# A change to a kernel

A Trainium2 kernel in Tile. Each change is traced through the code before it is run; then its result is given, and at the end why.

## The inputs

The reference program's inputs, by name, type and shape:

~~~text
x: float32 [32, 64, 128]
ctx_1024: float32 [32, 1601, 128]
mask_BxS2_ik0: int32 [32, 1601]
mask_1x1xSxS2_bk1: bool [1, 1, 64, 1601]
mask_BxSxS2_bk1: bool [32, 64, 1601]
L0_xattn_Wq: float32 [128, 128]
L0_xattn_bq: float32 [128]
L0_xattn_Wk: float32 [128, 128]
L0_xattn_bk: float32 [128]
L0_xattn_Wv: float32 [128, 128]
L0_xattn_bv: float32 [128]
L0_attn_W_to: float32 [64, 128]
L0_attn_log_decay: float32 [32]
L0_attn_frequencies: float32 [32]
L0_attn_W_from: float32 [128, 64]
L0_attn_ln1_g: float32 [128]
L0_attn_ln1_b: float32 [128]
L0_attn_ln3_g: float32 [128]
L0_attn_ln3_b: float32 [128]
L0_attn_W_ffn1: float32 [512, 128]
L0_attn_b_ffn1: float32 [512]
L0_attn_W_ffn2: float32 [128, 512]
L0_attn_b_ffn2: float32 [128]
L0_ffn_Wg: float32 [128, 16]
L0_ffn_w1: float32 [16, 128, 512]
L0_ffn_w2: float32 [16, 512, 128]
L1_xattn_Wq: float32 [128, 128]
L1_attn_W_attn: float32 [128, 256]
L1_attn_b_attn: float32 [256]
L1_attn_W_k2: float32 [128, 128]
L1_attn_b_k2: float32 [128]
L1_attn_W_proj: float32 [128, 128]
L1_attn_b_proj: float32 [128]
L1_ffn_uzman_embeddings: float32 [8, 128]
L1_ffn_W1: float32 [8, 128, 512]
L1_ffn_b1: float32 [8, 512]
L1_ffn_W2: float32 [8, 512, 128]
L1_ffn_b2: float32 [8, 128]
L1_ffn_onbellek_durumu: float32 [8]
L2_xattn_W_q: float32 [128, 128]
L2_xattn_W_k: float32 [128, 128]
L2_xattn_W_v: float32 [128, 128]
L2_xattn_W_o: float32 [128, 128]
L2_attn_W_in: float32 [512, 128]
L2_attn_conv_w: float32 [256, 1, 4]
L2_attn_conv_b: float32 [256]
L2_attn_W_x: float32 [96, 256]
L2_attn_W_dt: float32 [256, 64]
L2_attn_b_dt: float32 [256]
L2_attn_log_A: float32 [256, 16]
L2_attn_D_param: float32 [256]
L2_attn_W_out: float32 [128, 256]
L2_attn_ln_w: float32 [128]
L2_attn_ln_b: float32 [128]
L2_ffn_W_base: float32 [128, 128]
L2_ffn_b_base: float32 [128]
L2_ffn_Wd1: float32 [8, 128, 32]
L2_ffn_bd1: float32 [8, 32]
L2_ffn_Wd2: float32 [8, 32, 128]
L2_ffn_bd2: float32 [8, 128]
L2_ffn_Wa_down: float32 [8, 128, 64]
L2_ffn_ba_down: float32 [8, 64]
L2_ffn_Wa_up: float32 [8, 64, 128]
L2_ffn_ba_up: float32 [8, 128]
L3_xattn_Wq: float32 [128, 128]
L3_xattn_bq: float32 [128]
L3_xattn_Wk: float32 [128, 128]
L3_xattn_bk: float32 [128]
L3_xattn_Wv: float32 [128, 128]
L3_xattn_bv: float32 [128]
L3_attn_w_qkv: float32 [384, 128]
L3_attn_w_out: float32 [128, 128]
L3_ffn_w_gate: float32 [352, 128]
L3_ffn_w_up: float32 [352, 128]
L3_ffn_w_down: float32 [128, 352]
~~~

## The kernel

This version passes the check below. Parts that the changes do not touch are left out, as marked.

~~~python
import heapq
import math
from contextlib import ExitStack
import concourse.bass as bass
import concourse.tile as tile
from concourse import mybir
from concourse.masks import make_identity
F32 = mybir.dt.float32
F16 = mybir.dt.float16
BF16 = mybir.dt.bfloat16
I32 = mybir.dt.int32
U8 = mybir.dt.uint8
AF = mybir.ActivationFunctionType
ALU = mybir.AluOpType
AX = mybir.AxisListType
B, S, D, S2 = 32, 64, 128, 1601
NG = 4
GT = 4
KB0 = 1201
KC, NKC = 100, 4
KW = KC * NKC
NEG = -1.0e9
EPS = 1e-5
CH, NCHUNK = 128, 23
SLOT = {"L0_attn": "wbig", "L2_ffn": "wbig", "L0_xattn": "wx1", "L3_xattn": "wx1", "gates": "wgt", "L3_attn": "wgt"}
SIZES = [(64, 32), (512, 11), (1024, 6), (2048, 14), (4112, 11)]
SKEW = (4, 100, 14, 60)
def _blobs(i):
    import numpy as np
    T = lambda a: np.swapaxes(a, -1, -2)
    col = lambda v: v.reshape(-1, 128).T
    row = lambda v: np.broadcast_to(v.reshape(1, -1), (128, v.size))
    def pad(a):
        o = np.zeros((128,) + a.shape[1:], a.dtype)
        o[:a.shape[0]] = a
        return o
    chunk = lambda a: a.reshape(-1, 128, a.shape[-1]).swapaxes(0, 1)
    L = {}
    for x in ("L0_xattn", "L3_xattn"):
        L[x] = dict(WqT=T(i[x + "_Wq"]), WkT=T(i[x + "_Wk"]), Wv=i[x + "_Wv"], bq=col(i[x + "_bq"]), bk=col(i[x + "_bk"]), bv=row(i[x + "_bv"]))
    x = "L0_attn_"
    q4 = lambda a: np.tile(a, (4,) + (1,) * (a.ndim - 1))
    L["L0_attn"] = dict(w1=T(i[x + "W_ffn1"]), w2=chunk(T(i[x + "W_ffn2"])), g1=col(i[x + "ln1_g"]), b1=col(i[x + "ln1_b"]), g3=col(i[x + "ln3_g"]),
                        b3=col(i[x + "ln3_b"]), bf1=col(i[x + "b_ffn1"]), bf2=row(i[x + "b_ffn2"]), wf=np.tile(T(i[x + "W_from"]), (2, 1)),
                        wto=q4(i[x + "W_to"].reshape(2, 32, 128).swapaxes(0, 1)), ld=q4(i[x + "log_decay"].reshape(32, 1)), fr=q4(i[x + "frequencies"].reshape(32, 1)))
    x = "L1_ffn_"
    L["gates"] = dict(wg=i["L0_ffn_Wg"], wq1=i["L1_xattn_Wq"], wq1T=T(i["L1_xattn_Wq"]), emb=pad(i[x + "uzman_embeddings"]), on=row(i[x + "onbellek_durumu"]), b2=pad(i[x + "b2"]))
    x = "L1_attn_"
    L["L1_attn"] = dict(wa=i[x + "W_attn"], wk2=i[x + "W_k2"], wp=i[x + "W_proj"], ba=col(i[x + "b_attn"]), bk2=col(i[x + "b_k2"]), bp=row(i[x + "b_proj"]))
    x = "L2_xattn_"
    L["L2_xattn"] = {c: T(i[x + "W_" + c]) for c in "qkvo"}
    x = "L2_attn_"
    L["L2_attn"] = dict(win=T(i[x + "W_in"]), wx=chunk(T(i[x + "W_x"])), wdt=pad(T(i[x + "W_dt"])), wout=chunk(T(i[x + "W_out"])),
                        cw=chunk(i[x + "conv_w"].reshape(256, 4)), cb=col(i[x + "conv_b"]), bdt=col(i[x + "b_dt"]), dp=col(i[x + "D_param"]),
                        lw=col(i[x + "ln_w"]), lb=col(i[x + "ln_b"]), la=chunk(i[x + "log_A"]))
    x = "L2_ffn_"
    wd2 = np.zeros((2, 128, 4, 128), np.float32)
    for e in range(8):
        wd2[e // 4, 32 * (e % 4):32 * (e % 4) + 32, e % 4] = i[x + "Wd2"][e]
    L["L2_ffn"] = dict(wb=i[x + "W_base"], bb=row(i[x + "b_base"]), wd1=i[x + "Wd1"].swapaxes(0, 1), wd2=wd2.swapaxes(0, 1), bd1=col(i[x + "bd1"]),
                       wad=i[x + "Wa_down"].swapaxes(0, 1), bad=col(i[x + "ba_down"]), wau=chunk(i[x + "Wa_up"].reshape(512, 128)), bau=pad(i[x + "ba_up"]))
    L["L3_attn"] = dict(wqkv=T(i["L3_attn_w_qkv"]), wout=T(i["L3_attn_w_out"]))
    f = (1.0 / 10000.0 ** (np.arange(4, dtype=np.float32) / np.float32(4))).astype(np.float32)
    ang = (np.arange(S, dtype=np.float32)[None, :] * f[np.arange(D) % 4][:, None]).astype(np.float32)
    rot = np.zeros((D, D), np.float32)
    for c in range(D):
        rot[c + 4 if c % 8 < 4 else c - 4, c] = -1.0 if c % 8 < 4 else 1.0
    L["L3_attn"].update(rope=np.stack([np.cos(ang), np.sin(ang)], 1).astype(np.float32), rot=rot)
    x = "L3_ffn_"
    p352 = lambda a: np.concatenate([a, np.zeros((32, 128), a.dtype)]).reshape(3, 128, 128).swapaxes(0, 1)
    L["L3_ffn"] = dict(wg=p352(i[x + "w_gate"]), wu=p352(i[x + "w_up"]), wd=i[x + "w_down"])
    out = {}
    for k, d in L.items():
        at, n, parts = {}, 0, []
        for m, a in d.items():
            a = np.asarray(a).reshape(128, -1)
            at[m] = (n, a.shape[1])
            n += a.shape[1]
            parts.append(a)
        out[k] = (np.ascontiguousarray(np.concatenate(parts, 1)), at)
    return out
def layout(i):
# ... lines 83 to 88 left out
    E = 16
    o["moe0"] = np.concatenate([i["L0_ffn_w1"], i["L0_ffn_w2"].reshape(E, 4, 128, 128).swapaxes(1, 2).reshape(E, 128, 512)], 2)
    E = 8
    o["moe1"] = np.concatenate([i["L1_ffn_W1"], i["L1_ffn_W2"].reshape(E, 4, 128, 128).swapaxes(1, 2).reshape(E, 128, 512),
                                i["L1_ffn_b1"].reshape(E, 4, 128).swapaxes(1, 2)], 2).reshape(E * 128, 1028)
    o["bd2"] = i["L2_ffn_bd2"].reshape(1, 1024)
    return {k: np.ascontiguousarray(v) for k, v in o.items()}, {k: at for k, (_, at) in blobs.items()}
class Net:
    sizes = SIZES
    def __init__(self, ctx, tc, A, at, out):
        self.tc, self.nc, self.A, self.at, self.out = tc, tc.nc, A, at, out
        self.c = ctx.enter_context(tc.tile_pool(name="const", bufs=1))
        self.w = ctx.enter_context(tc.tile_pool(name="work", bufs=2))
        self.pp = ctx.enter_context(tc.tile_pool(name="psum", bufs=2, space=bass.MemoryType.PSUM))
        self.dr = ctx.enter_context(tc.tile_pool(name="dram", bufs=1, space=bass.MemoryType.DRAM))
        self._n = 0
        self._blob = {}
        self.free = {}
        self.done = set()
    def nm(self, s):
        self._n += 1
        return f"{s}_{self._n}"
    def ps(self, shape=(128, 512), dt=F32):
        return self.pp.tile(list(shape), dt, tag="ps", name=self.nm("ps"), bufs=6)
    def pl(self):
        return self.pp.tile([128, 512], F32, tag="pl", name=self.nm("pl"), bufs=2)
    def t(self, name, shape, dt=F32):
        n = 1
        for s in shape[1:]:
            n *= s
        n *= {F32: 4, I32: 4, F16: 2, BF16: 2, U8: 1}[dt]
        for size, bufs in self.sizes:
            if n <= size:
                el = {F32: 4, I32: 4, F16: 2, BF16: 2, U8: 1}[dt]
                return self.w.tile(list(shape), dt, tag=f"c{size}", name=self.nm(name), bufs=bufs)
        raise ValueError(name)
    def ct(self, tag, shape, dt=F32, slot=None, bufs=None):
        return self.c.tile(list(shape), dt, tag=slot or tag, name=self.nm(tag), **({"bufs": bufs} if bufs else {}))
    def mm(self, out, lhsT, rhs, start=True, stop=True, **kw):
        return self.nc.tensor.matmul(out, lhsT, rhs, start=start, stop=stop, **kw)
    def take(self, kind):
        while not self.free[kind]:
            yield 1
        return self.free[kind].pop(0)
    def give(self, kind, a):
        self.free[kind].append(a)
    def after(self, *marks):
        while not self.done.issuperset(marks):
            yield 1
    def mark(self, m):
        self.done.add(m)
        yield 0
    def blob(self, L):
        if L not in self._blob:
            a = self.A["w_" + L]
            tl = self.ct("w_" + L, list(a.shape), slot=SLOT.get(L))
            self.nc.sync.dma_start(tl, a)
            self._blob[L] = {k: tl[:, s:s + n] for k, (s, n) in self.at[L].items()}
        return self._blob[L]
    def init(self):
        nc = self.nc
        self.ident = self.ct("ident", [128, 128])
# ... lines 151 to 161 left out
    def store(self, g):
        self.nc.sync.dma_start(self.out[g * 512:(g + 1) * 512, :].rearrange("(j p) d -> p j d", p=128), self.x[g])
# ... lines 164 to 176 left out
    def center(self, x, mv, r, name="y"):
        nc = self.nc
        nb = self.t("lnnb", [128, GT])
        nc.vector.scalar_tensor_tensor(nb, mv[:, :, 0], -1.0, r, ALU.mult, ALU.mult)
        y = self.t(name, [128, GT, D])
        for j in range(GT):
            nc.scalar.activation(y[:, j, :], x[:, j, :], AF.Identity, bias=nb[:, j:j + 1], scale=r[:, j:j + 1])
        yield 1
        return y
    def ln(self, x, name="y"):
        mv, r = yield from self.stats(x)
        return (yield from self.center(x, mv, r, name=name))
    def ln2(self, x):
        nc = self.nc
        mv, r = yield from self.stats(x)
        y = yield from self.center(x, mv, r)
        q = self.t("lnq", [128, 3, GT])
        nc.vector.tensor_tensor(q[:, 0], r, r, ALU.mult)
        nc.vector.tensor_tensor(q[:, 0], q[:, 0], mv[:, :, 1], ALU.mult)
        nc.vector.tensor_scalar_add(q[:, 0], q[:, 0], EPS)
        nc.gpsimd.tensor_tensor(q[:, 1], q[:, 0], self.mhalf[:, 0:1].to_broadcast([128, GT]), ALU.pow)
        yield 1.3
        nc.vector.tensor_tensor(q[:, 2], q[:, 1], r, ALU.mult)
        return y, (yield from self.center(x, mv, q[:, 2], name="y2"))
    def tr(self, y, n=GT):
        p = self.ps()
        for j in range(n):
            self.nc.tensor.transpose(p[:, j * 128:(j + 1) * 128], y[:, j, :], self.ident)
        return p
    def yT(self, y, g=None, b=None, name="yT"):
        p = self.tr(y)
        o = self.t(name, [128, 512])
        if g is None:
            self.nc.scalar.copy(o, p)
        else:
            self.nc.scalar.activation(o, p, AF.Identity, bias=b, scale=g)
        yield 1.6
        return o
    def r3(self, a):
        return a.rearrange("p (j d) -> p j d", j=GT)
# ... lines 217 to 229 left out
    def mask0_pre(self):
        nc = self.nc
        mi = self.t("mi", [B, KW], I32)
        nc.sync.dma_start(mi, self.A["mask0"][:, KB0:KB0 + KW])
        self.mneg = self.ct("mneg", [B, KW], BF16)
        nc.vector.tensor_scalar(self.mneg, mi, 0, NEG, ALU.is_equal, ALU.mult)
        self.identb = self.ct("identb", [B, B], BF16)
        nc.vector.tensor_copy(self.identb, self.ident[0:B, 0:B])
    def mask3_pre(self):
        nc = self.nc
        self.negid = self.ct("negid", [128, 128], BF16)
        nc.vector.tensor_scalar(self.negid, self.ident, NEG, None, ALU.mult)
    def xattn1(self, L, g):
        nc, A = self.nc, self.A
# ... lines 244 to 255 left out
        nc.scalar.activation(zT, pz, AF.Identity, bias=m1[:, 128:129])
# ... lines 257 to 263 left out
        UN = self.t("UN", [128, GT, D])
        for j in range(GT):
# ... lines 266 to 284 left out
            P = self.t("P", [128, KW])
# ... lines 286 to 292 left out
            PT = self.t("PT", [KC, 512])
# ... lines 294 to 302 left out
        UT = yield from self.yT(UN)
# ... lines 304 to 308 left out
    def l0_attn_pre(self):
# ... lines 310 to 333 left out
        R = self.l0R = self.ct("l0R", [128, 128])
# ... lines 335 to 344 left out
    def l0_attn_a(self, g):
        nc = self.nc
        w = self.blob("L0_attn")
        y, y2 = yield from self.ln2(self.x[g])
        self.Y[g] = y
        hT = yield from self.yT(y2, w["g1"], w["b1"])
        o, q = 64 * (g % 2), g // 2
        if q not in self.scU:
            self.scU[q] = self.pl()
        self.mm(self.scU[q].rearrange("p (s b) -> p s b", b=8)[o:o + 64], self.wrT, hT.rearrange("p (b s) -> p s b", s=64), start=True, stop=False, skip_group_check=True)
        yield 1
    def l0_scan(self, q):
        nc = self.nc
        O = self.scO[q] = self.t("scO", [128, 8, 64])
        U = self.scU.pop(q)
        for s in range(64):
            u = U[:, 8 * s:8 * s + 8]
            if s > 0:
                self.mm(u, self.l0R, O[:, :, s - 1], start=False, stop=True, skip_group_check=True)
            nc.vector.tensor_scalar(O[:, :, s], u, 10.0, -10.0, ALU.min, ALU.max)
            yield 0.6
    def l0_attn_b(self, g):
        nc = self.nc
        w = self.blob("L0_attn")
        Y = self.Y.pop(g)
# ... lines 370 to 394 left out
    def moe_pre(self):
        nc = self.nc
        self.yd = self.dr.tile([B * S, D], F32, name=self.nm("yd"))
        self.eo = self.dr.tile([16 * 128, D], F32, name=self.nm("eo"))
        self.ydh = [self.dr.tile([B * S // 2, D], F32, name=self.nm("ydh")) for _ in range(2)]
        self.eoh = [self.dr.tile([NCHUNK * CH, D], F32, name=self.nm("eoh")) for _ in range(2)]
# ... lines 401 to 418 left out
        nc.gpsimd.iota(self.col, pattern=[[1, 128]], base=0, channel_multiplier=0, allow_small_or_imprecise_dtypes=True)
    def to_dram(self, yd, g, y):
        self.nc.sync.dma_start(yd[g * 512:(g + 1) * 512, :].rearrange("(j p) d -> p j d", p=128), y)
    def fetch(self, name, src, idx):
        r = self.t(name, [128, D])
        self.nc.gpsimd.indirect_dma_start(out=r, out_offset=None, in_=src, in_offset=bass.IndirectOffsetOnAxis(ap=idx, axis=0))
        return r
# ... lines 426 to 433 left out
        pl = self.ps()
# ... lines 435 to 438 left out
    def l0_ffn(self):
        nc, A = self.nc, self.A
        E, C, NT = 16, 128, 16
        lg, eo = self.lg, self.eo
# ... lines 443 to 445 left out
        be = lambda a: a.unsqueeze(2).to_broadcast([128, E, NT])
        g1 = self.t("gts", [128, 12, NT])
        mx, gs, gate, mw, loc, base, val, gv = (g1[:, i] for i in range(8))
# ... lines 449 to 471 left out
        inv = self.t("ginv", [128, E], I32)
# ... lines 473 to 514 left out
    def l1_xattn_pre(self):
        nc = self.nc
        w = self.blob("gates")
        p = self.ps()
        self.mm(p[:, 0:128], w["wq1"], w["wq1"])
        self.l1m = self.ct("l1m", [128, 128])
        nc.scalar.activation(self.l1m, p[:, 0:128], AF.Copy, scale=1.0 / math.sqrt(D))
        msk = self.ct("l1msk", [128, 2, 64])
        nc.gpsimd.memset(msk, 0.0)
        nc.gpsimd.affine_select(msk, msk, pattern=[[-64, 2], [-1, 64]], compare_op=ALU.is_ge, fill=-1.0e30, base=0, channel_multiplier=1)
        nc.gpsimd.affine_select(msk[:, 0], msk[:, 0], pattern=[[0, 64]], compare_op=ALU.is_ge, fill=-1.0e30, base=63, channel_multiplier=-1)
        self.l1msk = msk.rearrange("p b k -> p (b k)")
    def l1_xattn(self, g):
        nc, A = self.nc, self.A
# ... lines 529 to 550 left out
        P = self.t("P1", [128, GT, 128])
# ... lines 552 to 555 left out
        PT = yield from self.yT(P, name="PT1")
# ... lines 557 to 562 left out
        UT = yield from self.yT(un)
# ... lines 564 to 568 left out
    NK, NX, NQ, NM = 4, 5, 3, 2
    def stacks(self, nk, nk2=0):
        for kind, n, order in (("K", nk, (0, 1)), ("K2", nk2, (1, 0))):
            self.free[kind] = [self.ct("KB", [98, 4, 512], F16, slot="kslot", bufs=self.NK) for _ in range(n)]
            for a in self.free[kind]:
                for r, z in enumerate(order):
                    self.nc.sync.dma_start(a[96 + r:97 + r], self.zo[z:z + 1].unsqueeze(1).to_broadcast([1, 4, 512]))
    def heads_pre(self):
# ... lines 577 to 580 left out
        self.zo = self.dr.tile([2, 512], F16, name=self.nm("zo"))
# ... lines 582 to 620 left out
    def split(self, p, bias, n, name):
        nc = self.nc
        HL = self.t(name, [128, 2, n], F16)
        if bias is None:
            nc.scalar.copy(HL[:, 0], p)
            nc.vector.tensor_tensor(HL[:, 1], p, HL[:, 0], ALU.subtract)
        else:
            nc.scalar.activation(HL[:, 0], p, AF.Identity, bias=bias)
            nc.vector.scalar_tensor_tensor(HL[:, 1], p, bias, HL[:, 0], ALU.add, ALU.subtract)
        return HL
    def restack(self, dst, HL, n, order, dram=None):
        nc = self.nc
        if dram is None:
            dram = self.dr.tile([128, 2, n], F16, name=self.nm("hl"))
            nc.sync.dma_start(dram, HL)
        for r, k in enumerate(order):
            nc.sync.dma_start(dst[32 * r:32 * r + 32], dram[:, k, :].rearrange("(j r) t -> r j t", j=4))
    def make_q(self, p, bias=None):
        HL = self.split(p, bias, 512, "qHL")
        yield 1.5
        BQ = yield from self.take("Q")
        self.restack(BQ, HL, 512, (0, 0, 1))
        return BQ
    def heads_q(self, BQ, j):
        QX = self.t("QX", [98, 2, 4, 4, 64], F16)
        for h in range(4):
            self.nc.vector.tensor_scalar(QX[0:97, :, :, h, :], BQ[:, :, j * 128:j * 128 + 128].rearrange("p j (b q) -> p b j q", q=64), self.HM[:, h:h + 1], None, ALU.mult)
        return QX
    def make_k(self, p, bias=None, kind="K"):
        HL = self.split(p, bias, 512, "kHL")
        yield 1.5
        KB = yield from self.take(kind)
        self.restack(KB, HL, 512, (0, 1, 0))
        return KB
    def put_max(self, dst, nmx):
        nc = self.nc
        n = nmx.shape[1] * 8
        pm = self.ps([n, 128], F16)
        nc.tensor.transpose(pm, nmx.rearrange("p b u -> p (b u)"), self.identh)
        ms = self.t("ms", [n, 128], F16)
        nc.scalar.copy(ms, pm)
        nc.sync.dma_start(dst, ms)
    def hv(self, a):
        return a.rearrange("p (h d) -> p h d", d=8)
# ... lines 665 to 717 left out
    def l1_attn(self, g):
# ... lines 719 to 726 left out
        BQ = yield from self.make_q(p, w["ba"][:, 0:1])
        p = self.ps()
        self.mm(p, w["wa"][:, 128:256], yT)
        KB = yield from self.make_k(p, w["ba"][:, 1:2])
# ... lines 731 to 734 left out
        O = self.t("O1", [128, GT, D])
        QX = self.heads_q(BQ, 0)
        for j in range(GT):
# ... lines 738 to 742 left out
            VX = yield from self.take("V")
# ... lines 744 to 751 left out
            VX = yield from self.take("V")
            for i in range(2):
                nc.scalar.copy(VX[64 * i:64 * i + 64, :, 16 * i:16 * i + 8], self.hv(pe[64 * i:64 * i + 64, 0:D]))
            O2 = self.t("O1j", [128, D])
            yield from self.heads_out(Es, VX, O2, nz=self.nz)
            nc.gpsimd.tensor_add(O[:, j, :], O1, O2)
            QX = Qn
# ... lines 759 to 767 left out
    def l1_ffn_pre(self):
# ... lines 769 to 780 left out
        p = self.ps()
        nc.tensor.transpose(p[:, 0:8], emb, self.ident[0:8, 0:8])
        nc.tensor.transpose(p[:, 8:16], eb, self.ident[0:8, 0:8])
        self.ebT = self.ct("ebT", [128, 16])
        nc.vector.tensor_copy(self.ebT, p[:, 0:16])
        self.sims = {}
        self.ons = self.ct("ons", [128, 8])
        nc.vector.tensor_scalar(self.ons, w["on"], 0.1, None, ALU.mult)
# ... lines 789 to 804 left out
    def l1_ffn(self, half):
        nc, A = self.nc, self.A
        w = self.blob("gates")
        yd, eo = self.ydh[half], self.eoh[half]
        E, NT = 8, 8
        T3 = [128, NT, E]
        bt = lambda a: a.unsqueeze(2).to_broadcast(T3)
        be = lambda a: a.unsqueeze(1).to_broadcast(T3)
        pv, nrm = self.sims.pop(half)
        g1 = self.t("l1g", [128, 16, NT])
# ... lines 815 to 823 left out
        def pick(src, mm_, order, oh):
            nc.vector.tensor_tensor(k, src, bt(mm_), ALU.is_equal)
            nc.vector.tensor_tensor(k, k, be(order), ALU.mult)
            nc.vector.tensor_reduce(m, k, AX.X, ALU.max)
            nc.vector.tensor_tensor(oh, k, bt(m), ALU.is_equal)
        sim = pv[:, :, 0:8]
        nc.vector.tensor_reduce(s1, sim, AX.X, ALU.min)
        pick(sim, s1, self.asc, o1)
        nc.vector.scalar_tensor_tensor(sc, o1, -1.0e30, sc, ALU.mult, ALU.add)
# ... lines 833 to 842 left out
        pre = self.t("l1pre", [128, E, NT], F16)
        nc.vector.tensor_tensor(pre, inc, oh, ALU.subtract)
        p = self.ps()
        self.mm(p[:, 0:E * NT], self.tri, fl(oh), start=True, stop=False)
# ... lines 847 to 850 left out
        cnt = self.t("l1cnt", [128, 4, E])
        nc.vector.tensor_scalar(cnt[:, 0], p[:, 128:136], float(CH - 1), 1.0 / CH, ALU.add, ALU.mult)
        ci = self.t("l1ci", [128, E], I32)
        nc.vector.tensor_scalar(cnt[:, 0], cnt[:, 0], 0.5 - 0.5 / CH, None, ALU.subtract)
        nc.vector.tensor_copy(ci, cnt[:, 0])
        nc.vector.tensor_copy(cnt[:, 1], ci)
        nc.vector.tensor_tensor_scan(cnt[:, 2], self.onesh[:, 0:E], cnt[:, 1], 0.0, ALU.mult, ALU.add)
        nc.vector.tensor_tensor(cnt[:, 3], cnt[:, 2], cnt[:, 1], ALU.subtract)
        nc.vector.tensor_scalar(cnt[:, 3], cnt[:, 3], float(CH), None, ALU.mult)
        ps_ = self.t("l1ps", [128, E, NT])
        nc.vector.tensor_tensor(ps_, p[:, 0:E * NT].rearrange("p (e t) -> p e t", t=NT), cnt[:, 3].unsqueeze(2).to_broadcast([128, E, NT]), ALU.add)
        sl = self.t("l1sl", [128, 2, NT])
        for i, o in enumerate((oa, ob)):
# ... lines 864 to 867 left out
        NB = NCHUNK * CH // 128
# ... lines 869 to 874 left out
        for i in range(2):
            qh = self.t("l1qh", [128, NT, NB], F16)
            nc.vector.tensor_tensor(qh, self.col[:, 0:NB].unsqueeze(1).to_broadcast([128, NT, NB]), pf[:, 1, i].unsqueeze(2).to_broadcast([128, NT, NB]), ALU.is_equal)
            nc.vector.tensor_tensor(qh, qh, self.tok[:, 0:NT].unsqueeze(2).to_broadcast([128, NT, NB]), ALU.mult)
            for t in range(NT):
                hot = self.t("hot", [128, 128], F16)
                nc.vector.tensor_scalar(hot, self.col, pf[:, 0, i, t:t + 1], None, ALU.is_equal)
                self.mm(pi[:, 0:NB], hot, qh[:, t], start=i == 0 and t == 0, stop=i == 1 and t == NT - 1)
        inv = self.t("l1inv", [128, NB], I32)
        nc.vector.tensor_copy(inv, pi[:, 0:NB])
        it = self.t("l1it", [1, NCHUNK, E])
        nc.gpsimd.iota(it, pattern=[[1, NCHUNK], [0, E]], base=0, channel_multiplier=0, allow_small_or_imprecise_dtypes=True)
        nc.vector.tensor_tensor(it, it, cnt[0:1, 2].unsqueeze(1).to_broadcast([1, NCHUNK, E]), ALU.is_ge)
        ee = self.t("l1ee", [1, NCHUNK])
        nc.vector.tensor_reduce(ee, it, AX.X, ALU.add)
        nc.vector.tensor_scalar(ee, ee, float(E - 1), 128.0, ALU.min, ALU.mult)
        ei = self.t("l1ei", [1, NCHUNK], I32)
        nc.vector.tensor_copy(ei, ee)
        nc.vector.tensor_tensor(s2, s2, s1, ALU.subtract)
        nc.scalar.activation(s2, s2, AF.Exp)
        nc.vector.tensor_scalar(s1, s2, 1.0, None, ALU.add)
        nc.vector.reciprocal(wa, s1)
        nc.vector.tensor_tensor(s2, s2, wa, ALU.mult)
        nc.vector.tensor_tensor(oa, oa, bt(wa), ALU.mult)
        nc.vector.tensor_tensor(ob, ob, bt(s2), ALU.mult)
        nc.vector.tensor_tensor(oa, oa, ob, ALU.add)
        yield 20
        for c in range(NCHUNK):
            wm = self.t("mw", [128, 1028])
            r = nc.sync.value_load(ei[0:1, c:c + 1], min_val=0, max_val=(E - 1) * 128)
            nc.sync.dma_start(wm, A["moe1"][bass.ds(r, 128), :])
            xs = self.fetch("mxs", yd[:, :], inv[:, c:c + 1])
            p = self.ps()
            nc.tensor.transpose(p[:, 0:128], xs, self.ident)
            xT = self.t("mxT", [128, 128])
            nc.vector.tensor_copy(xT, p[:, 0:128])
            yield 1
            h = self.t("mh", [128, 512])
            p = self.ps()
            for f in range(4):
                self.mm(p[:, f * 128:(f + 1) * 128], wm[:, f * 128:(f + 1) * 128], xT)
                nc.scalar.activation(h[:, f * 128:(f + 1) * 128], p[:, f * 128:(f + 1) * 128], AF.Gelu, bias=wm[:, 1024 + f:1025 + f])
            yield 1
            p = self.ps()
            for f in range(4):
                self.mm(p[:, 0:128], h[:, f * 128:(f + 1) * 128], wm[:, 512 + f * 128:640 + f * 128], start=f == 0, stop=f == 3)
            if c % 2 == 0:
                o = self.t("mo", [128, 2, 128])
            nc.vector.tensor_copy(o[:, c % 2], p[:, 0:128])
            if c % 2 == 1 or c == NCHUNK - 1:
                nc.sync.dma_start(eo[(c - c % 2) * CH:(c + 1) * CH, :].rearrange("(e p) d -> p e d", p=128), o[:, 0:c % 2 + 1])
            yield 1
        for r in range(2):
            x = self.x[2 * half + r]
            pw = self.ps()
            for j in range(GT):
                nc.tensor.transpose(pw[0:8, j * 128:(j + 1) * 128], oa[:, r * GT + j, :], self.ident)
            wT = self.t("l1wT", [8, 512])
            nc.vector.tensor_copy(wT, pw[0:8, :])
            p = self.ps()
            for j in range(GT):
                self.mm(p[:, j * 128:(j + 1) * 128], wT[:, j * 128:(j + 1) * 128], w["b2"][0:8])
            nc.vector.tensor_add(x, self.r3(p), x)
            yield 1
            for j in range(GT):
                t = r * GT + j
                for i, wt in enumerate((wa, s2)):
                    q = self.fetch("mr", eo[:, :], si[:, i, t:t + 1])
                    nc.vector.scalar_tensor_tensor(x[:, j, :], q, wt[:, t:t + 1], x[:, j, :], ALU.mult, ALU.add)
                yield 2
    def l2_xattn_pre(self):
        nc, A = self.nc, self.A
# ... lines 947 to 953 left out
        mn = self.t("m1n", [1, 2])
        nc.vector.tensor_reduce(mn[:, 0:1], mu, AX.X, ALU.min)
        nc.vector.tensor_scalar(mn[:, 1:2], mn[:, 0:1], 60000.0, -60000.0, ALU.mult, ALU.add)
        nc.vector.tensor_scalar(rows[:, 0], mu, mn[:, 1:2], None, ALU.mult)
        self.krow = self.dr.tile([2, KW], F16, name="krow")
        nc.sync.dma_start(self.krow.unsqueeze(0), rows)
        self.kD = [self.dr.tile([96, 4, KW], F16, name=f"kD{b}") for b in range(B)]
        self.vD = [self.dr.tile([KC, NKC, 16, 9], F32, name=f"vD{b}") for b in range(B)]
    def l2_stacks(self):
        KX = [self.ct("KX", [98, 4, KW], F16, slot="xslot", bufs=self.NX) for _ in range(self.NX)]
        for a in KX:
            self.nc.sync.dma_start(a[96:98], self.krow.unsqueeze(1).to_broadcast([2, 4, KW]))
        self.free["X"] = KX
        self.free["L2"] = [0, 1]
    def l2_kv(self, t):
        nc, A = self.nc, self.A
# ... lines 970 to 972 left out
        HL = self.t("kxHL", [128, 2, 2, KW], F16)
        for i in range(2):
            pk = self.ps()
            self.mm(pk[:, 0:KW], w["k"], cT[:, i, :])
            nc.scalar.copy(HL[:, 0, i], pk[:, 0:KW])
            nc.vector.tensor_tensor(HL[:, 1, i], pk[:, 0:KW], HL[:, 0, i], ALU.subtract)
            yield 1
        for i in range(2):
            for r, k in enumerate((0, 1, 0)):
                nc.sync.dma_start(self.kD[2 * t + i][32 * r:32 * r + 32].rearrange("r j k -> j r k"), HL[:, k, i])
            V = self.vk[i]
            pv = self.ps()
            for c in range(NKC):
                self.mm(pv[0:KC, c * 128:(c + 1) * 128], cT[:, i, c * KC:(c + 1) * KC], w["v"])
            nc.scalar.copy(V[:, :, :, 0:8], pv[0:KC, :].rearrange("p (c h d) -> p c h d", h=16, d=8))
            nc.sync.dma_start(self.vD[2 * t + i], V)
            yield 1
    def l2_xattn(self, g):
# ... lines 991 to 999 left out
        BQ = yield from self.make_q(p)
        O = self.t("O1", [128, GT, D])
        yield 5
        kxs, vns, pos, QXs = {}, {}, {}, {}
        def loads(b):
            kx = yield from self.take("X")
            nc.sync.dma_start(kx[0:96], self.kD[8 * g + b])
            vn = self.w.tile([KC, NKC, 16, 9], F32, tag="vn", name=self.nm("vn"), bufs=self.NX)
            nc.sync.dma_start(vn, self.vD[8 * g + b])
            kxs[b], vns[b] = kx, vn
# ... lines 1010 to 1025 left out
        def stepB(b, c):
# ... lines 1027 to 1031 left out
            for z in range(2):
# ... lines 1033 to 1035 left out
                E = self.t("E", [128, 512])
                nc.scalar.activation(E[0:KC], pb[0:KC], AF.Exp, scale=sc)
                yield 0.6
                for h in range(8 * z, 8 * z + 8):
# ... lines 1040 to 1043 left out
            if i == 1 and c == NKC - 1:
                so = self.t("so2", [128, 512])
                nc.scalar.copy(so, po)
                pt = self.tr(so.rearrange("p (j t) -> p j t", j=4))
                v = pt.rearrange("p (h e) -> p h e", e=32)
                rs = self.t("rsh", [128, 16])
                nc.vector.reciprocal(rs, v[:, :, 8])
                nc.vector.tensor_tensor(self.hv(O[:, j, :]), v[:, :, 0:8], rs.unsqueeze(2).to_broadcast([128, 16, 8]), ALU.mult)
        LAG = 6
        yield from loads(0)
# ... lines 1054 to 1060 left out
        OT = yield from self.yT(O)
# ... lines 1062 to 1066 left out
    def l2_attn_pre(self):
        nc = self.nc
        w = self.blob("L2_attn")
        self.free["M"] = [0] * self.NM
        self.An = self.ct("l2A", [128, 2, 16])
        nc.scalar.activation(self.An, w["la"].rearrange("p (c n) -> p c n", c=2), AF.Exp)
        nc.vector.tensor_scalar(self.An, self.An, -1.0, None, ALU.mult)
        self.e32 = self.ct("e32", [96, 32], BF16)
        for r in range(3):
            nc.vector.tensor_copy(self.e32[32 * r:32 * r + 32], self.ident[32 * r:32 * r + 32, 32 * r:32 * r + 32])
    def l2_attn(self, g):
        nc = self.nc
        w = self.blob("L2_attn")
        wx = w["wx"].rearrange("p (c n) -> p c n", c=2)
        wout = w["wout"].rearrange("p (c n) -> p c n", c=2)
        cw = w["cw"].rearrange("p (c k) -> p c k", c=2)
        An = self.An
        x = self.x[g]
        turn = yield from self.take("M")
        y, y2 = yield from self.ln2(x)
        xnT = yield from self.yT(y2, w["lw"], w["lb"])
        nc.gpsimd.tensor_add(x, x, y)
        u = self.t("su", [128, 2, 512])
        for c in range(2):
            p = self.ps()
            self.mm(p, w["win"][:, c * 128:(c + 1) * 128], xnT)
            xp = p.rearrange("p (b s) -> p b s", s=64)
            a = self.t("cva", [128, 8, 64])
            nc.scalar.activation(a, xp, AF.Copy, scale=cw[:, c, 3:4])
            for k in range(1, 4):
                nc.vector.scalar_tensor_tensor(a[:, :, k:], xp[:, :, :64 - k], cw[:, c, 3 - k:4 - k], a[:, :, k:], ALU.mult, ALU.add)
            nc.scalar.activation(u[:, c, :], a.rearrange("p b s -> p (b s)"), AF.Silu, bias=w["cb"][:, c:c + 1])
            yield 4
        p = self.ps()
        for c in range(2):
            self.mm(p[0:96, :], wx[:, c, :], u[:, c, :], start=c == 0, stop=c == 1)
        dl = self.t("sdl", [64, 512])
        nc.scalar.copy(dl, p[0:64, :])
        st = self.t("sst", [96, 512], BF16)
        r1 = self.t("sr1", [32, 512])
        nc.scalar.copy(st[0:32], p[64:96, :])
        nc.vector.tensor_tensor(r1, p[64:96, :], st[0:32], ALU.subtract)
        nc.scalar.copy(st[32:64], r1)
        nc.vector.tensor_tensor(st[64:96], r1, st[32:64], ALU.subtract)
        yield 3
        dt = self.t("sdt", [128, 2, 512])
        e = self.t("sp1", [128, 2, 512])
        v = self.t("sp2", [128, 2, 512])
        for c in range(2):
            p = self.ps()
            self.mm(p, w["wdt"][0:64, c * 128:(c + 1) * 128], dl)
            nc.vector.tensor_scalar(e[:, c], p, w["bdt"][:, c:c + 1], 0.0, ALU.add, ALU.min)
            yield 1.5
        nc.scalar.activation(e, e, AF.Exp)
        nc.vector.tensor_scalar(v, e, 1.0, None, ALU.add)
        nc.scalar.activation(dt, v, AF.Ln)
        nc.vector.scalar_tensor_tensor(v, v, 1.0, e, ALU.subtract, ALU.subtract)
        nc.vector.tensor_tensor(dt, dt, v, ALU.subtract)
        nc.vector.tensor_scalar(dt, dt, 0.001, 0.001, ALU.add, ALU.max)
        nc.vector.tensor_scalar(dt, dt, 0.1, None, ALU.min)
        du = self.t("sdu", [128, 2, 512])
        nc.vector.tensor_tensor(du, dt, u, ALU.mult)
        nc.vector.memset(dt.rearrange("p c (b s) -> p (c b) s", s=64)[:, :, 0:1], 1.0e30)
        ya = self.t("sya", [128, 2, 512])
        for c in range(2):
            nc.vector.tensor_scalar(ya[:, c, :], u[:, c, :], w["dp"][:, c:c + 1], None, ALU.mult)
        yield 8
        b2 = lambda a: a.unsqueeze(1).to_broadcast([128, 2, 512])
        f = lambda a: a.rearrange("p c t -> p (c t)")
        for n in range(16):
            pB = self.pl()
            self.mm(pB, self.e32[:, n:n + 1].to_broadcast([96, 128]), st)
            dA = self.t("sdA", [128, 2, 512])
            for c in range(2):
                nc.scalar.activation(dA[:, c, :], dt[:, c, :], AF.Exp, scale=An[:, c, n:n + 1])
            h = self.t("sh", [128, 2, 512])
            nc.vector.tensor_tensor(h, du, b2(pB), ALU.mult)
            pC = self.pl()
            self.mm(pC, self.e32[:, 16 + n:17 + n].to_broadcast([96, 128]), st)
            nc.vector.tensor_tensor_scan(f(h), f(dA), f(h), 0.0, ALU.mult, ALU.add)
            nc.vector.tensor_tensor(h, h, b2(pC), ALU.mult)
            nc.gpsimd.tensor_tensor(ya, ya, h, ALU.add)
            yield 4
        for c in range(2):
            p = self.ps()
            self.mm(p, w["win"][:, 256 + c * 128:384 + c * 128], xnT)
            sz = self.t("sz", [128, 512])
            nc.scalar.activation(sz, p, AF.Silu)
            nc.vector.tensor_tensor(ya[:, c, :], ya[:, c, :], sz, ALU.mult)
            yield 1.5
        self.give("M", turn)
        p = self.ps()
        for j in range(GT):
            for c in range(2):
                self.mm(p[:, j * 128:(j + 1) * 128], ya[:, c, j * 128:(j + 1) * 128], wout[:, c, :], start=c == 0, stop=c == 1)
        nc.vector.tensor_add(x, self.r3(p), x)
        yield 5
    def l2_ffn_pre(self):
        nc, A = self.nc, self.A
        w = self.blob("L2_ffn")
        E = 8
        self.b2k = self.ct("l2b2k", [3, 1024], BF16)
        for i in range(2):
# ... lines 1170 to 1173 left out
            nc.vector.tensor_copy(b2s[:, 0], bd2)
            nc.vector.tensor_tensor(r1, bd2, b2s[:, 0], ALU.subtract)
            nc.vector.tensor_copy(b2s[:, 1], r1)
            nc.vector.tensor_tensor(b2s[:, 2], r1, b2s[:, 1], ALU.subtract)
            for r in range(3):
                nc.sync.dma_start(self.b2k[r:r + 1, i * 512:(i + 1) * 512], b2s[:, r, :])
# ... lines 1180 to 1187 left out
        self.es = self.ct("l2es", [E, 4, 2, 64], F16)
        nc.vector.tensor_copy(self.es.rearrange("p i e r -> p (i e) r"), self.ident[0:8, 0:8].unsqueeze(2).to_broadcast([8, 8, 64]))
    def l2_ffn(self, g):
        nc = self.nc
        w = self.blob("L2_ffn")
        E = 8
# ... lines 1194 to 1199 left out
        for i in range(2):
            p = self.ps()
            self.mm(p, w["wd1"][:, 128 * i:128 * i + 128], yT)
            nc.scalar.activation(h[:, i, :], p, AF.Relu, bias=w["bd1"][:, i:i + 1])
            yield 1
        ls = self.t("l2ls", [128, GT, E])
        for j in range(GT):
            for i in range(2):
# ... lines 1208 to 1210 left out
                df = self.t("l2df", [128, 4, 128])
                nc.vector.tensor_tensor(df, p.rearrange("p (e d) -> p e d", e=4), y[:, j, :].unsqueeze(1).to_broadcast([128, 4, 128]), ALU.subtract)
                scr = self.t("l2sc", [128, 128])
                for e in range(4):
                    nc.scalar.activation(scr, df[:, e, :], AF.Square, accum_out=ls[:, j, 4 * i + e:4 * i + e + 1])
                yield 1.2
        pl = self.ps()
# ... lines 1218 to 1220 left out
        nc.vector.tensor_copy(lt[:, 0], pl[0:8, 0:8])
        nc.tensor.transpose(pl[0:8, 16:24], lt[:, 0], self.ident[0:8, 0:8])
        m = self.t("l2m", [8, 2])
        nc.vector.tensor_copy(lt[:, 0], pl[0:8, 16:24])
        nc.vector.tensor_reduce(m[:, 0:1], lt[:, 0], AX.X, ALU.min)
        nc.vector.tensor_scalar(lt[:, 1], lt[:, 0], m[:, 0:1], None, ALU.is_equal)
        nc.vector.tensor_tensor(lt[:, 1], lt[:, 1], self.desc[0:8, 8:16], ALU.mult)
        nc.vector.tensor_reduce(m[:, 1:2], lt[:, 1], AX.X, ALU.max)
        nc.vector.tensor_scalar(lt[:, 2], lt[:, 1], m[:, 1:2], None, ALU.is_equal)
        nc.tensor.transpose(pl[0:8, 32:40], lt[:, 2], self.ident[0:8, 0:8])
        oh = self.t("l2oh", [8, 8])
        ohh = self.t("l2ohh", [8, 8], F16)
# ... lines 1233 to 1238 left out
        oht = self.t("l2oht", [8, 8, 64])
        nc.vector.tensor_copy(oht, oh.unsqueeze(2).to_broadcast([8, 8, 64]))
        yield 4
        a = []
        bs = lambda q: q.rearrange("p (b s) -> p b s", s=64)
        for i in range(4):
            p = self.ps()
            self.mm(p, w["wad"][:, 128 * i:128 * i + 128], yT)
            a.append(self.t("ffa", [128, 512]))
            nc.scalar.activation(a[i], p, AF.Relu, bias=w["bad"][:, i:i + 1])
            nc.gpsimd.tensor_tensor(bs(a[i]), bs(a[i]), mk[:, i, :].unsqueeze(2).to_broadcast([128, 8, 64]), ALU.mult)
            yield 1.2
        p = self.ps()
# ... lines 1252 to 1260 left out
    def l3_attn_pre(self):
# ... lines 1262 to 1264 left out
        for i in range(2):
            nc.tensor.transpose(pt[:, i * 128:(i + 1) * 128], w["wqkv"][:, i * 128:(i + 1) * 128], self.ident)
        wn = self.t("l3wn", [128, 256])
        nc.vector.tensor_copy(wn, pt[:, 0:256])
# ... lines 1269 to 1273 left out
    def l3_attn(self, g):
# ... lines 1275 to 1280 left out
        for i in range(2):
            r = [self.t("ra", [128, 8, 64]), self.t("rb", [128, 8, 64])]
            for z, wt in enumerate((w["wqkv"], self.l3wr)):
                q = self.ps()
                self.mm(q, wt[:, i * 128:(i + 1) * 128], yT)
                nc.vector.tensor_tensor(r[z], q.rearrange("p (b s) -> p b s", s=64), cs[:, z, :].unsqueeze(1).to_broadcast([128, 8, 64]), ALU.mult)
                yield 0.9
            nc.gpsimd.tensor_tensor(r[0], r[0], r[1], ALU.add)
            rr = r[0].rearrange("p b s -> p (b s)")
            qk.append((yield from (self.make_q if i == 0 else self.make_k)(rr)))
        pv = self.ps()
        for j in range(GT):
            self.mm(pv[:, j * 128:(j + 1) * 128], yT[:, j * 128:(j + 1) * 128], w["wqkv"][:, 256:384])
        vs = self.t("vs", [128, GT, D])
        nc.scalar.copy(vs, self.r3(pv))
        yield 4
        O = self.t("O1", [128, GT, D])
        QX = self.heads_q(qk[0], 0)
        for j in range(GT):
# ... lines 1300 to 1303 left out
            VX = yield from self.take("V")
# ... lines 1305 to 1307 left out
            QX = Qn
        self.give("Q", qk[0])
        self.give("K", qk[1])
        OT = yield from self.yT(O)
# ... lines 1312 to 1333 left out
    TIL = ((0, 128), (128, 128), (256, 96))
    def l3_ffn_pre(self):
# ... lines 1336 to 1340 left out
        N = 352
# ... lines 1342 to 1356 left out
    def l3_ffn(self, g):
        nc = self.nc
        N = 352
# ... lines 1360 to 1388 left out
def run(*gens):
    for g in gens:
        for _ in g:
            pass
def chain(*gens):
    for g in gens:
        yield from g
def merge(*pairs):
    heap = [(start, i, g) for i, (start, g) in enumerate(pairs)]
    heapq.heapify(heap)
    while heap:
        at, i, g = heapq.heappop(heap)
        for step in g:
            heapq.heappush(heap, (at + step, i, g))
            break
class General(Net):
    sizes = [(64, 24), (512, 12), (1024, 8), (2048, 12), (4112, 10), (8192, 7)]
    NK, NQ = 2, 1
    KBS = [(i * 128, min(128, S2 - i * 128)) for i in range(13)]
    KCS = [(i * 512, min(512, S2 - i * 512)) for i in range(4)]
    def spill(self):
        self.xd = self.dr.tile([B * S, D], F32, name=self.nm("xd"))
        for g in range(NG):
            self.nc.sync.dma_start(self.xd[g * 512:(g + 1) * 512, :].rearrange("(j p) d -> p j d", p=128), self.x[g])
    def fill(self):
        for g in range(NG):
            self.nc.sync.dma_start(self.x[g], self.xd[g * 512:(g + 1) * 512, :].rearrange("(j p) d -> p j d", p=128))
    def head(self, b):
        nc, A = self.nc, self.A
# ... lines 1418 to 1436 left out
    def weigh(self, P, n, vn):
        nc = self.nc
        PT = self.t("gPT", [128, 13, n])
        for c0 in range(0, 13, 4):
# ... lines 1441 to 1449 left out
    def tail(self, b, x, U, w):
        nc = self.nc
        p = self.ps()
        nc.tensor.transpose(p[:, 0:S], U, self.ident[0:S, 0:S])
        UT = self.t("gyT", [128, S])
        nc.scalar.copy(UT, p[:, 0:S])
        o = self.ps()
        self.mm(o[0:S, 0:D], UT, w)
        nc.vector.tensor_add(x, o[0:S, 0:D], x)
        nc.sync.dma_start(self.xd[bass.ds(b * S, S), :], x)
    def dense1(self, L):
        nc, A = self.nc, self.A
# ... lines 1462 to 1464 left out
        with self.tc.For_i(0, B, 1) as b:
# ... lines 1466 to 1495 left out
            U = self.t("gU", [S, D])
# ... lines 1497 to 1500 left out
    def dense_heads(self):
        nc, A = self.nc, self.A
        w = self.blob("L2_xattn")
        self.spill()
        HH = self.t("gHH", [128, 16])
# ... lines 1506 to 1513 left out
        HQ = self.ct("gHQ", [128, 16])
        nc.vector.tensor_copy(HQ, HH)
        with self.tc.For_i(0, B, 1) as b:
# ... lines 1517 to 1519 left out
            QM = self.t("gQM", [128, 16, S])
            nc.vector.tensor_tensor(QM, p[:, 0:S].unsqueeze(1).to_broadcast([128, 16, S]), HQ.unsqueeze(2).to_broadcast([128, 16, S]), ALU.mult)
            KT = self.t("gKT", [128, S2])
# ... lines 1523 to 1526 left out
            V = self.t("gV", [128, 13, D])
# ... lines 1528 to 1531 left out
            O = self.t("gO", [S, D])
# ... lines 1533 to 1555 left out
    nc, A = n.nc, n.A
# ... lines 1557 to 1568 left out
    def words(src, P, nt, at):
        m = big("um", [P, nt, 1604], U8)
        nc.vector.memset(m.bitcast(I32)[:, :, 0:1], 0x01010101)
        nc.sync.dma_start(m[:, :, 3:1604], src)
        mn = n.t("umn", [P, 2, nt])
        for i, (k0, k1) in enumerate(((0, 301), (301, 401))):
            nc.vector.tensor_reduce(mn[:, i], m.bitcast(F32)[:, :, k0:k1], AX.X, ALU.min)
        nc.vector.tensor_scalar(f[0:P, at:at + nt], mn[:, 0], one[0:P], None, ALU.is_lt)
        nc.vector.tensor_scalar(f[0:P, at + nt:at + 2 * nt], mn[:, 1], one[0:P], None, ALU.is_ge)
        return m
# ... lines 1579 to 1629 left out
def emit(tc, A, at, out, stages=range(12), force=None, skew=None):
    global SKEW
    SKEW = skew or SKEW
# ... lines 1633 to 1637 left out
        on = lambda k, f: f if k in stages else (lambda g: iter(()))
# ... lines 1639 to 1654 left out
        def first(g):
            yield from on(0, lambda g: n.xattn1("L0_xattn", g))(g)
            if 1 in stages:
                yield from n.l0_attn_a(g)
                yield from n.mark(("a", g))
                yield from n.after(("s", g // 2))
                yield from n.l0_attn_b(g)
            yield from on(2, n.l0_ffn_gate)(g)
        def scan(q):
            if 1 in stages:
                yield from n.after(("a", 2 * q), ("a", 2 * q + 1))
                yield from n.l0_scan(q)
                yield from n.mark(("s", q))
# ... lines 1668 to 1703 left out
        def mix():
            for h in range(2):
                if 5 in stages:
                    yield from n.after(("r", 2 * h), ("r", 2 * h + 1))
                    yield from n.l1_ffn(h)
                    yield from n.mark(("f", h))
            if 10 in stages:
                n.l3_attn_pre()
            yield from n.mark("p")
# ... lines 1713 to 1717 left out
def kernel(**inputs):
# ... lines 1719 to 1721 left out
    arrays, at = layout({k: np.asarray(v) for k, v in inputs.items()})
    nc = bacc.Bacc("TRN2", target_bir_lowering=False, num_devices=1)
    A, named = {}, {}
    for k, a in arrays.items():
        named[f"in_{k}"] = a
        A[k] = nc.dram_tensor(f"in_{k}", a.shape, mybir.dt.from_np(a.dtype), kind="ExternalInput").ap()
    out = nc.dram_tensor("out", (B * S, D), F32, kind="ExternalOutput").ap()
# ... lines 1729 to 1733 left out
~~~

## The check

Each version is built for the chip and then run in the instruction-level simulator with its race detector on. The run must end, and the outputs must be finite and agree with the reference within bounds. A version can fail by a data race, a semaphore race, a deadlock, NaN or inf, wrong values, a read of memory that it has not written, or a refusal by the build. The simulator fills memory that was never written with NaN and refuses most reads of bytes that still belong to an earlier tile. Tile gives a tile its slot at its first write; tiles of one tag take their slots in the order in which the code first writes them, while other ready work may be reordered; a deadlock over slots is found when the kernel is built. The race detector takes semaphore waits and drains, with what follows from them, as order. Queue order serves between TensorE's matmuls and transposes, except in the row-tile case below; on another engine it does not order a compute instruction's write after an earlier compute instruction's read, whatever the distance. It also counts as data races, when nothing orders them, two engines on one PSUM bank and 32-partition quadrant, reads included; two matmuls from different row tiles of one tiling mode into one bank and quadrant; and two Pool instructions in which different Q7 cores both read or both write the same 16 partitions, the cores being counted from each operand's start partition. A wait on an engine's compute instruction covers its earlier compute instructions. Most reads of SBUF or PSUM bytes last written under another tensor's name are refused, padding included.

## Change 1, to the kernel above

~~~diff
--- before.py
+++ after.py
@@ -24,7 +24,7 @@
 CH, NCHUNK = 128, 23
 SLOT = {"L0_attn": "wbig", "L2_ffn": "wbig", "L0_xattn": "wx1", "L3_xattn": "wx1", "gates": "wgt", "L3_attn": "wgt"}
 SIZES = [(64, 32), (512, 11), (1024, 6), (2048, 14), (4112, 11)]
-SKEW = (4, 100, 14, 60)
+SKEW = (4, 50, 14, 60)
 def _blobs(i):
     import numpy as np
     T = lambda a: np.swapaxes(a, -1, -2)
@@ -899,31 +899,36 @@
         nc.vector.tensor_tensor(ob, ob, bt(s2), ALU.mult)
         nc.vector.tensor_tensor(oa, oa, ob, ALU.add)
         yield 20
-        for c in range(NCHUNK):
-            wm = self.t("mw", [128, 1028])
-            r = nc.sync.value_load(ei[0:1, c:c + 1], min_val=0, max_val=(E - 1) * 128)
-            nc.sync.dma_start(wm, A["moe1"][bass.ds(r, 128), :])
-            xs = self.fetch("mxs", yd[:, :], inv[:, c:c + 1])
+        for c0 in range(0, NCHUNK, 2):
+            n = min(2, NCHUNK - c0)
+            h = self.t("mh", [128, 2, 4, 128])
+            wms = []
+            for i in range(n):
+                c = c0 + i
+                wm = self.t("mw", [128, 1028])
+                wms.append(wm)
+                q = nc.sync.value_load(ei[0:1, c:c + 1], min_val=0, max_val=(E - 1) * 128)
+                nc.sync.dma_start(wm, A["moe1"][bass.ds(q, 128), :])
+                xs = self.fetch("mxs", yd[:, :], inv[:, c:c + 1])
+                p = self.ps()
+                nc.tensor.transpose(p[:, 0:128], xs, self.ident)
+                xT = self.t("mxT", [128, 128])
+                nc.vector.tensor_copy(xT, p[:, 0:128])
+                yield 1
+                p = self.ps()
+                for f in range(4):
+                    self.mm(p[:, f * 128:(f + 1) * 128], wm[:, f * 128:(f + 1) * 128], xT)
+                nc.vector.tensor_tensor(h[:, i], p.rearrange("p (f t) -> p f t", f=4), wm[:, 1024:1028].unsqueeze(2).to_broadcast([128, 4, 128]), ALU.add)
+                yield 1
+            nc.scalar.activation(h[:, 0:n], h[:, 0:n], AF.Gelu)
             p = self.ps()
-            nc.tensor.transpose(p[:, 0:128], xs, self.ident)
-            xT = self.t("mxT", [128, 128])
-            nc.vector.tensor_copy(xT, p[:, 0:128])
-            yield 1
-            h = self.t("mh", [128, 512])
-            p = self.ps()
-            for f in range(4):
-                self.mm(p[:, f * 128:(f + 1) * 128], wm[:, f * 128:(f + 1) * 128], xT)
-                nc.scalar.activation(h[:, f * 128:(f + 1) * 128], p[:, f * 128:(f + 1) * 128], AF.Gelu, bias=wm[:, 1024 + f:1025 + f])
-            yield 1
-            p = self.ps()
-            for f in range(4):
-                self.mm(p[:, 0:128], h[:, f * 128:(f + 1) * 128], wm[:, 512 + f * 128:640 + f * 128], start=f == 0, stop=f == 3)
-            if c % 2 == 0:
-                o = self.t("mo", [128, 2, 128])
-            nc.vector.tensor_copy(o[:, c % 2], p[:, 0:128])
-            if c % 2 == 1 or c == NCHUNK - 1:
-                nc.sync.dma_start(eo[(c - c % 2) * CH:(c + 1) * CH, :].rearrange("(e p) d -> p e d", p=128), o[:, 0:c % 2 + 1])
-            yield 1
+            for i in range(n):
+                for f in range(4):
+                    self.mm(p[:, i * 128:(i + 1) * 128], h[:, i, f], wms[i][:, 512 + f * 128:640 + f * 128], start=f == 0, stop=f == 3)
+            o = self.t("mo", [128, 2, 128])
+            nc.vector.tensor_copy(o[:, 0:n], p[:, 0:n * 128].rearrange("p (i d) -> p i d", d=128))
+            nc.sync.dma_start(eo[c0 * CH:(c0 + n) * CH, :].rearrange("(e p) d -> p e d", p=128), o[:, 0:n])
+            yield 2
         for r in range(2):
             x = self.x[2 * half + r]
             pw = self.ps()
@@ -1087,16 +1092,23 @@
         xnT = yield from self.yT(y2, w["lw"], w["lb"])
         nc.gpsimd.tensor_add(x, x, y)
         u = self.t("su", [128, 2, 512])
+        sz = self.t("sz", [128, 2, 512])
         for c in range(2):
             p = self.ps()
             self.mm(p, w["win"][:, c * 128:(c + 1) * 128], xnT)
             xp = p.rearrange("p (b s) -> p b s", s=64)
-            a = self.t("cva", [128, 8, 64])
-            nc.scalar.activation(a, xp, AF.Copy, scale=cw[:, c, 3:4])
+            a = u[:, c, :].rearrange("p (b s) -> p b s", s=64)
+            nc.scalar.activation(a, xp, AF.Identity, bias=w["cb"][:, c:c + 1], scale=cw[:, c, 3:4])
             for k in range(1, 4):
                 nc.vector.scalar_tensor_tensor(a[:, :, k:], xp[:, :, :64 - k], cw[:, c, 3 - k:4 - k], a[:, :, k:], ALU.mult, ALU.add)
-            nc.scalar.activation(u[:, c, :], a.rearrange("p b s -> p (b s)"), AF.Silu, bias=w["cb"][:, c:c + 1])
-            yield 4
+            yield 3
+        for c in range(2):
+            p = self.ps()
+            self.mm(p, w["win"][:, 256 + c * 128:384 + c * 128], xnT)
+            nc.scalar.copy(sz[:, c, :], p)
+        nc.scalar.activation(u, u, AF.Silu)
+        nc.scalar.activation(sz, sz, AF.Silu)
+        yield 3
         p = self.ps()
         for c in range(2):
             self.mm(p[0:96, :], wx[:, c, :], u[:, c, :], start=c == 0, stop=c == 1)
@@ -1147,13 +1159,8 @@
             nc.vector.tensor_tensor(h, h, b2(pC), ALU.mult)
             nc.gpsimd.tensor_tensor(ya, ya, h, ALU.add)
             yield 4
-        for c in range(2):
-            p = self.ps()
-            self.mm(p, w["win"][:, 256 + c * 128:384 + c * 128], xnT)
-            sz = self.t("sz", [128, 512])
-            nc.scalar.activation(sz, p, AF.Silu)
-            nc.vector.tensor_tensor(ya[:, c, :], ya[:, c, :], sz, ALU.mult)
-            yield 1.5
+        nc.vector.tensor_tensor(ya, ya, sz, ALU.mult)
+        yield 1.5
         self.give("M", turn)
         p = self.ps()
         for j in range(GT):
~~~

### Trace

1. Hunks in order.
 - `SKEW` second entry goes from 100 to 50. It is read in `emit`, and its use is in left-out lines.
 - The `l1_ffn` chunk loop now runs in pairs. `mh` becomes `[128, 2, 4, 128]`, `mw` is kept in `wms`, bias is added on VectorE, there is one Gelu per pair, both outputs share one PSUM tile, and `mo` and its store come once per pair.
 - `l2_attn` head: `cva` disappears and the convolution builds in `u`. `sz` becomes `[128, 2, 512]`, filled early, and both Silus are batched.
 - `l2_attn` tail: two matmuls and Silus become one multiply `ya * sz`.

2. Pair loop, indices. NCHUNK is 23, so c0 = 0, 2, ..., 22.
 - c0=0: n=2, c = 0 and 1, store to `eo` rows 0:256.
 - c0=10: c = 10 and 11, rows 1280:1536.
 - c0=22: n = min(2, 1) = 1, c = 22, rows 2816:2944. `eoh` has 23·128 = 2944 rows, so the end is exact.
 - With n=1, Gelu takes `h[:, 0:1]`, the copy takes `p[:, 0:128]`, and the store takes `o[:, 0:1]`. All were written in that trip, and `h[:, 1]` is not read.

3. Are the bias columns right? The old bias was `wm[:, 1024 + f:1025 + f]` for block f. The new operand `wm[:, 1024:1028].unsqueeze(2).to_broadcast([128, 4, 128])` gives column 1024+f to every t of block f, and `p` is viewed `p (f t)`. The values agree. The add has one PSUM input (`p`) and one SBUF input (`wm`), within the VectorE limit of one tensor input from PSUM. Output is fp32 in SBUF. Gelu in place then reads all n·512 values.

4. Does the shared output bank lose a partial sum? For i=0, f=0..3 accumulate into columns 0:128. Then i=1, f=0 has `start=True` on columns 128:256. The Trainium skill's PSUM page says `first_mm` clears the bits of the whole bank on the written quadrants, not the data. Group 0 has issued its last matmul by then, and matmuls complete in program order, so its sums stay. Group 1's f=1..3 find their bits set by f=0 and add. The copy reads both afterwards, through Tile's tracking. The two groups are never open together.

5. Names. The new `n`, `q`, `c0` and `wms` are local. `r` is no longer the register, and the later `for r in range(2)` sets it anyway; `q` is reassigned by `fetch("mr", ...)`. `wms[i]` keeps each weight tile until its second matmuls; Tile's release depends on all accessors. `oa`, `si`, `wa` and `s2` are untouched. Uses of `n` in the left-out lines of `l1_ffn` cannot be seen.

6. Convolution in `u`. Old: a = cw3·x, three shifted adds, then Silu(a + cb). New: `AF.Identity, bias=w["cb"][:, c:c + 1], scale=cw[:, c, 3:4]` gives cw3·x + cb, the adds follow, then Silu(u). Each add reads and writes `a[:, :, k:]` at the same index, while its shifted operand is `xp` in PSUM. Nothing is read after being overwritten. Each c fills 512 columns, so `activation(u, u, AF.Silu)` reads 1024 written values. The first reader of u as activated is `wx` matmul c=0, later in code and ordered by tracked dependency.

7. Gate. Columns 256:384 and 384:512 of `win` go to `sz[:, 0]` and `sz[:, 1]`, as before. `nc.scalar.copy(sz[:, c, :], p)` writes every element before Silu. The tail multiply has equal shapes [128, 2, 512], both SBUF. `ya` was last written by the Pool add at n=15, a cross-engine dependency that Tile waits on.

8. Slot classes. `mh` is 2·4·128·4 = 4096 bytes, so it moves from c2048 to c4112. `sz` moves likewise, and `cva` leaves c2048. c4112 keeps 11 slots and the pools do not grow, so space is unchanged. Can the slots deadlock?

9. `l2_attn` live set in code order, a slot being taken at the first write.
 - After the gate: u, sz.
 - During the dt loop: u, sz, e. `v` and `dt` are first written after it, in one unyielded run: u, sz, e, v, dt = 5.
 - Then e and v end: u, sz, dt, du, ya = 5.
 - At `yield 8` sz, dt, du, ya = 4 remain.
 - Each n trip adds `sdA` and `sh`: 6 inside the trip, 4 at the yield.

 dt, du and ya already outlive 32 later tiles of the tag over 11 slots, so allocation takes free slots and not a fixed rotation.

10. NM = 2 admits two such generators. One inside a trip (6) and one at a yield (4) make 10 of 11; before it was 5 + 3 = 8. `l1_ffn` now holds mw, mw, mh = 3 at the second yield of a pair, against one `mw` before. `QX` (4096 bytes) and `kxHL` (3200 bytes) use the class too. Two `l2_attn` in their loops with `l1_ffn` mid-pair would need 10 + 3 = 13, above the 11, and a cycle at build if the holders cannot finish until the waiting tile is served. Does that overlap occur? `mix` runs half 1 straight after half 0 once `("r", 2)` and `("r", 3)` are marked. A group's `l2_attn` presumably follows its own `l2_xattn`. The generators joining these, and where `SKEW[1]` enters, are in left-out lines of `emit`. A half of `l1_ffn` costs about 20 + 69 + 18 = 107 steps, comparable with one `l2_xattn` plus the head of `l2_attn`, so the overlap is neither shown nor excluded.

11. Other waits. The `take("M")` and `give("M", turn)` pair remains, with the give now after the single multiply. PSUM `ps` tiles in both loops finish their readers before the yield that follows, so none is newly held across yields. The removed Silu matmuls take their tracked waits with them.

12. Weighing. Arithmetic, indices, bank use and operand rules all close. The one open danger is c4112 running out of slots under the new interleaving: 10 of 11 for two `l2_attn`, with other users beside them. The printed lines do not establish that coincidence. The riskiest new access is the second group's start in the shared bank, closed by the `for i` / `for f` nesting that finishes group 0 first. The forecast is a pass, with a build-time slot deadlock as the main alternative.

Verdict before the run: it passes the check (chance of passing: 62 in 100).

### Result

The version deadlocked.

~~~text
DeadlockException: Deadlock detected!
Tile vn_2724_12351 (needed by I-12352, InstDMACopy from kernel.py::1013) is waiting for a slot of tag 'vn' of pool 'work' (bufs=5); all of that tag's slots are held by vn_2555_11665, vn_2563_11699, vn_2580_11757, vn_2626_11947, vn_2680_12158.
Tile pl_2708_12273 (needed by I-12274, InstMatmult from kernel.py::128) is waiting for a slot of tag 'pl' of pool 'psum' (bufs=2); all of that tag's slots are held by pl_2690_12207, pl_2693_12214.
Tile sh_2692_12212 (needed by I-12213, InstTensorTensor from kernel.py::1155) is waiting for a slot of tag 'c4112' of pool 'work' (bufs=11); all of that tag's slots are held by QX_2556_11667, QX_2603_11846, sdA_2691_12209, sdt_2313_10593, sdt_2662_12086, sdu_2332_10673, sdu_2681_12167, sya_2333_10676, sya_2682_12170, sz_2243_10290, sz_2601_11831.
If the tiles on a line above must be live at the same time, raise bufs= for their tag or give some of them another tag.
  line 1736, in kernel: with tile.TileContext(nc) as tc:
~~~

## Trying a fix

Steps 10 and 12 name it: two `l2_attn` need 10 of c4112's 11. The message holds `sdt`, `sdu`, `sya`, `sz` twice, `sdA_2691` and two `QX`; `sh_2692` is the twelfth. The early, long-held `sz` set it off; a repair must park the gate outside SBUF during the trips.

~~~diff
--- before.py
+++ after.py
@@ -1109,4 +1109,6 @@
         nc.scalar.activation(u, u, AF.Silu)
         nc.scalar.activation(sz, sz, AF.Silu)
+        szd = self.dr.tile([128, 2, 512], F32, name=self.nm("szd"))
+        nc.sync.dma_start(szd, sz)
         yield 3
         p = self.ps()
@@ -1160,4 +1162,6 @@
             nc.gpsimd.tensor_tensor(ya, ya, h, ALU.add)
             yield 4
+        sz = self.t("sz", [128, 2, 512])
+        nc.sync.dma_start(sz, szd)
         nc.vector.tensor_tensor(ya, ya, sz, ALU.mult)
         yield 1.5
~~~

Each generator then holds three tiles of c4112 at a trip's yield and five inside, so two need 8, and the two `QX` make 10 of 11. At the tail `dt` and `du` are dead when `sz` returns. The DRAM round trip keeps fp32 and is tracked like `restack`. The remaining risk is another overlap under `SKEW` 50, such as `mw`, `mw`, `mh` or further `QX` tiles; a pass is somewhat likelier. Chance of passing: 66 in 100.

The patched version passed the check.

The run confirms that with the gate parked in `szd` the slots suffice; it did not run on a chip. The patch cures the fault for the check and keeps both early Silus. It adds a DRAM store and reload of 4096 bytes per partition per group. "must park the gate outside SBUF" is false: computing it after the loop, as the earlier kernel did, also frees the slot.

## Why change 1 failed

The deciding rule comes from the message: a tile needs a free slot of its tag, and `c4112` has 11. In the earlier kernel `sz` was a 2048-byte tile made after the loop, so each `l2_attn` carried three tiles of the class from trip to trip. With two `QX`, `sdA` and `sh`, that gave 3 + 3 + 2 + 2 = 10. The change adds one long-held `sz` for each of the two generators, which makes 12.

On a chip. The build stops while the instructions are being ordered, so no program exists and nothing reaches a chip.

The trace in hindsight. Step 10 went wrong. It counted "10 of 11" for two `l2_attn`, named `QX` as a user of the class, then tested only `l1_ffn` ("10 + 3 = 13"). The message lists no `mw` or `mh`. Step 10 never added `QX` to the ten.

The printed `QX = self.t("QX", [98, 2, 4, 4, 64], F16)` is 4096 bytes, and `QXs` in `l2_xattn` is a dictionary that can keep several by key. Two with the ten give 12 slots against 11, a warning readable before the run, though the exact interleaving was not. Which generator owns each of the two `QX`, and which reads release them, rests on left-out lines.

Of the PSUM tags, step 11 examined only `ps`. The `pl` tiles, with `bufs=2`, join the deadlock: `pl_2690` and `pl_2693`, numbered around `sdA_2691` and `sh_2692`, are the trip's `pB` and `pC`, and neither can be released before `sh` is written. Another matmul waits for a `pl` slot.

Step 10 also gave a half of `l1_ffn` 69 chunk steps. The new loop has 11·6 + 4 = 70, so the printed yields sum to 108. Step 10 also put `mw, mw, mh = 3` at the second yield of a pair. The second `mw` is written only after that yield, so two are held there and three from the third yield. Step 12's pass rested on the slot count that left `QX` out.

To carry over. When a tile is made larger or earlier so that it spans a long loop, add up its size class over every generator that can run at once, including each named user of the class, and compare the total with `bufs`. Follow which scarce PSUM tiles stay held while the unserved tile waits: a total above `bufs` deadlocks only where the holders cannot finish until that tile is served.
